# A change to a kernel

A Trainium2 kernel in raw Bass. Each change is traced through the code before it is run; then its result is given, and at the end why.

## The inputs

The reference program's inputs, by name, type and shape:

~~~text
x: float32 [16, 512, 512]
ctx_768: float32 [16, 120, 384]
g_xattn: float32 [1]
g_ffn: float32 [1]
L0_xattn_Wq: float32 [512, 512]
L0_xattn_bq: float32 [512]
L0_xattn_Wk: float32 [384, 512]
L0_xattn_bk: float32 [512]
L0_xattn_Wv: float32 [384, 512]
L0_xattn_bv: float32 [512]
L0_xattn_Wo: float32 [512, 512]
L0_xattn_bo: float32 [512]
L0_ffn_weight_q: int8 [512, 512]
L0_ffn_weight_scale: float32 [512]
L0_ffn_bias: float32 [512]
~~~

## The kernel

This version passes the check below. Parts that the changes do not touch are left out, as marked.

~~~python
from contextlib import ExitStack
import numpy as np
import concourse.bass as bass
from concourse import mybir
ALU = mybir.AluOpType
ACT = mybir.ActivationFunctionType
AX = mybir.AxisListType
F32 = mybir.dt.float32
F32R = mybir.dt.float32r
BF16 = mybir.dt.bfloat16
I8 = mybir.dt.int8
I32 = mybir.dt.int32
P = 128
HEADS = 16
DH = 32
ROWG = P // DH
BANK = 512
LN_EPS = 1e-5
Q_EPS = 1e-6
Q_MAX = 127.0
MAGIC = 1.5 * 2.0 ** 23
class Batch:
    def __init__(self, half, parity):
        self.half, self.parity = half, parity
    def nth(self, per, k=0):
        return self.half * (2 * per) + (self.parity * per + k + 1)
    def after(self):
        return Batch(self.half + self.parity, 1 - self.parity)
    def before(self):
        return Batch(self.half - (1 - self.parity), 1 - self.parity)
def wait_apart(engine, semaphore, value, carrier):
    engine.wait_ge(semaphore, value)
    engine.sem_inc(carrier, 1)
def gated_layer(nc, x, ctx_t, consts_f32, consts_bf16, g_xattn, g_ffn, wq, bq, wk, bk, wv, bv, wo, bo,
                wq8, w_scale, w_bias, out):
    B, S, D = x.shape
    PAIRS, _, CT, KEYS2 = ctx_t.shape
    KEYS = KEYS2 // 2
    QT = S // P
    DT = D // P
    SCALE = float(DH) ** -0.5
# ... lines 42 to 44 left out
    with ExitStack() as ctx:
        def sb(name, shape, dt=F32):
            return ctx.enter_context(nc.sbuf_tensor(name, shape, dt))
        def ps(name, shape, dt=F32):
            return ctx.enter_context(nc.psum_tensor(name, shape, dt))
        def sem(name):
            return ctx.enter_context(nc.semaphore(name))
# ... lines 52 to 67 left out
        ln_rstd = sb("ln_rstd", [P, QT, 2])
# ... lines 69 to 77 left out
        row_max = sb("row_max", [P, QT, HEADS])
# ... lines 79 to 86 left out
        q_amax, q_xs, q_rec, q_mul = (sb(f"q_{s}", [P, QT]) for s in ("amax", "xs", "rec", "mul"))
        q_top = sb("q_top", [P, QT])
        cen = [sb(f"cen{i}", [P, D]) for i in range(2)]
# ... lines 90 to 92 left out
        scores = ps("scores", [P, ROWG, BANK])
        pv_ps, sum_ps = ps("pv_ps", [P, BANK]), ps("sum_ps", [P, BANK])
        bank_a, bank_b = ps("bank_a", [P, BANK]), ps("bank_b", [P, BANK])
# ... lines 96 to 110 left out
        xt_hi_done, x_split = sem("xt_hi_done"), sem("x_split")
        k_done, k_hi_done, k_split = sem("k_done"), sem("k_hi_done"), sem("k_split")
        q_done, q_hi_done, q_split = sem("q_done"), sem("q_hi_done"), sem("q_split")
        v_done, v_ready = sem("v_done"), sem("v_ready")
        a_done, max_done = sem("a_done"), sem("max_done")
# ... lines 116 to 126 left out
        proj_done, x1_ready = sem("proj_done"), sem("x1_ready")
        x1_stats, x1_mean, x1_neg = sem("x1_stats"), sem("x1_mean"), sem("x1_neg")
        x1_pool = sem("x1_pool")
        cen_ready = sem("cen_ready")
        quant_steps = sem("quant_steps")
        scaled = sem("scaled")
        z_ready = sem("z_ready")
        z_turned, zt_ready = sem("z_turned"), sem("zt_ready")
        ffn_done, u_ready = sem("ffn_done"), sem("u_ready")
        x1b_ready = sem("x1b_ready")
        out_ready = sem("out_ready")
        dve_waits, pool_waits = sem("dve_waits"), sem("pool_waits")
        block = ctx.enter_context(nc.Block())
        FIRST, LAST = Batch(0, 0), Batch(PAIRS - 1, 1)
        SECOND, THIRD = FIRST.after(), FIRST.after().after()
        LAST2, LAST3 = LAST.before(), LAST.before().before()
        LOOPS = PAIRS - 2
# ... lines 144 to 146 left out
        CONSTS = 13
        PER_Q, PER_K = 12, 12
        QUADS = [slice(r * DH, (r + 1) * DH) for r in range(ROWG)]
        def keys_of(b):
            return slice(b.parity * KEYS, (b.parity + 1) * KEYS)
        @block.sync
        def _(sp):
            def load_x(b, t):
                sp.dma_start(x_in[b.parity][:, t], x_v[b.half * 2 + b.parity, t]).then_inc(x_landed[b.parity][t], 16)
            def store(b, t):
                sp.wait_ge(out_ready, b.nth(QT, t))
                sp.dma_start(out_v[b.half * 2 + b.parity, t], x1[:, t]).then_inc(out_stored[t], 16)
            def load_ctx(pair):
                sp.dma_start(ctx_sb[:], ctx_t[pair]).then_inc(ctx_landed, 16)
            def stack_q(n, g):
                sp.wait_ge(q_split, n.nth(DT, 2 * g + 1))
                for r in range(ROWG):
                    heads = slice(2 * g * ROWG + r, 2 * (g + 1) * ROWG, ROWG)
                    for rows, part in ((QUADS[0], q_hi), (QUADS[1], q_lo), (QUADS[2], q_hi)):
                        sp.dma_start(q_stack[rows, heads].bitcast(F32),
                                     part[QUADS[r]].bitcast(F32)).then_inc(q_stacked[g], 16)
# ... lines 168 to 207 left out
            def step(i, n, f, tail=True, pair_of_n=None, new_pair=None):
                last = i.before()
                def next_x(t):
                    if f:
                        sp.wait_ge(xb_ready, i.nth(QT, t))
                        load_x(f, t)
                if tail:
                    store(last, 1)
                next_x(0)
                if tail:
                    store(last, 2)
                next_x(1)
                if n:
                    stack_q(n, 0)
                if tail:
                    store(last, 3)
                next_x(2)
                if n:
                    sp.wait_ge(s_done, i.nth(DT, 3))
                    if pair_of_n is not None:
                        sp.wait_ge(k_split, pair_of_n * DT + DT)
                    stack_k(n)
                next_x(3)
                if n:
                    stack_q(n, 1)
                if new_pair is not None:
                    sp.wait_ge(v_done, n.nth(1))
                    load_ctx(new_pair)
                if n:
                    stack_max(n)
                store(i, 0)
# ... lines 239 to 253 left out
        def _(pe):
            PASSES = 3
# ... lines 256 to 259 left out
            def turn_x(n, t, bank):
                pe.wait_ge(xn_ready, n.nth(QT, t))
                for c in range(DT):
                    ins = pe.transpose(bank[:, c * P:(c + 1) * P], xn[t % 2][:, c * P:(c + 1) * P], ident_f[:])
                ins.then_inc(x_turned, 1)
            def project_q(n, j, bank, tiles=range(DT)):
                cols = slice(j * P, (j + 1) * P)
                for c in tiles:
                    ins = three(bank[:], (wq_hi[:, c, cols], wq_lo[:, c, cols]), (xt_hi[:, c], xt_lo[:, c]),
                                c == 0, c == DT - 1)
                if tiles[-1] == DT - 1:
                    ins.then_inc(q_done, 1)
            def project_k(j, bank):
                for c in range(CT):
                    ins = pe.matmul(bank[:, 0:KEYS2], wk_sb[:, c, j * P:(j + 1) * P], ctx_sb[:, c],
                                    start=c == 0, stop=c == CT - 1)
                ins.then_inc(k_done, 1)
            def project_v(n, bank):
                for c in range(CT):
                    ins = pe.matmul(bank[0:KEYS, :], ctx_sb[:, c, keys_of(n)], wv_sb[:, c],
                                    start=c == 0, stop=c == CT - 1)
                ins.then_inc(v_done, 1)
            def scores_by_query(n, j):
                pe.wait_ge(q_stacked[j // 2], n.nth(1) * (16 * PER_Q))
                if j == 0:
                    pe.wait_ge(k_stacked, n.nth(1) * (16 * PER_K))
                for half in range(2):
                    if j > 0:
                        pe.wait_ge(max_done, n.nth(2 * DT, 2 * (j - 1) + half))
                    for t in range(QT):
                        for r in (2 * half, 2 * half + 1):
                            h = j * ROWG + r
                            ins = pe.matmul(scores[:, r, t * KEYS:(t + 1) * KEYS], q_stack[0:3 * DH, h, t * P:(t + 1) * P],
                                            k_stack[0:3 * DH, h], start=True, stop=True)
                    ins.then_inc(a_done, 1)
            def turn_max(n, bank):
                pe.wait_ge(max_split, n.nth(2, 1))
# ... lines 297 to 300 left out
            def scores_by_key(i, j):
                if j == 0:
                    pe.wait_ge(max_stacked, i.nth(1) * 32)
                else:
                    pe.wait_ge(p_ready, i.nth(DT, j - 1))
                for r in range(ROWG):
                    h = j * ROWG + r
                    ins = pe.matmul(scores[0:KEYS, r], k_stack[:, h], q_stack[:, h], start=True, stop=True)
                ins.then_inc(s_done, 1)
            def attend(i, j):
                pe.wait_ge(p_ready, i.nth(DT, j))
                if j > 0:
                    pe.wait_ge(o_copied, i.nth(DT, j - 1))
                    pe.wait_ge(log_done, i.nth(DT, j - 1))
                for r in range(ROWG):
                    g = slice(r * DH, (r + 1) * DH)
                    h = slice((j * ROWG + r) * DH, (j * ROWG + r + 1) * DH)
                    pe.matmul(pv_ps[g, :], v_sb[0:KEYS, h], probs[0:KEYS, r], start=True, stop=True)
                for r in range(ROWG):
                    g = slice(r * DH, (r + 1) * DH)
                    ins = pe.matmul(sum_ps[g, :], ones_f[0:KEYS, :], probs[0:KEYS, r], start=True, stop=True)
                ins.then_inc(pv_done, 1)
# ... lines 323 to 328 left out
            def turn_z(i, t, bank):
                pe.wait_ge(z_ready, i.nth(QT, t))
                turned = bank[:, 0:D // 2].bitcast(BF16)
                for c in range(DT):
                    ins = pe.transpose(turned[:, c * P:(c + 1) * P], z_b[t % 2][:, c * P:(c + 1) * P], ident_b[:])
                ins.then_inc(z_turned, 1)
            def quantised_layer(i, t, bank):
                pe.wait_ge(zt_ready, i.nth(QT, t))
                for c in range(DT):
                    ins = pe.matmul(bank[:], zt[t % 2][:, c], w8_b[:, c], start=c == 0, stop=c == DT - 1)
                ins.then_inc(ffn_done, 1)
            def step(i, n, f, tail=True, new_pair=None):
                last = i.before() if tail else None
# ... lines 342 to 344 left out
                if n:
                    pe.wait_ge(x_split, n.nth(QT, 3))
                    project_q(n, 0, bank_b, range(DT // 2))
                else:
                    pe.wait_ge(u_ready, last.nth(QT, 0))
                scores_by_key(i, 1)
                attend(i, 0)
                if n:
                    project_q(n, 0, bank_b, range(DT // 2, DT))
                if tail:
                    pe.wait_ge(u_ready, last.nth(QT, 1))
                    turn_z(last, 2, bank_a)
                scores_by_key(i, 2)
                attend(i, 1)
                if tail:
                    quantised_layer(last, 2, bank_a)
                if n:
                    pe.wait_ge(q_split, n.nth(DT, 0))
                    project_q(n, 1, bank_b)
                scores_by_key(i, 3)
                attend(i, 2)
                if tail:
                    pe.wait_ge(u_ready, last.nth(QT, 2))
                    turn_z(last, 3, bank_a)
                if n:
                    pe.wait_ge(q_split, n.nth(DT, 1))
                    project_v(n, bank_b)
                attend(i, 3)
                if tail:
                    quantised_layer(last, 3, bank_a)
                if n:
                    pe.wait_ge(v_ready, n.nth(1))
                    project_q(n, 2, bank_b)
                    if tail:
                        pe.wait_ge(u_ready, last.nth(QT, 3))
                    project_q(n, 3, bank_a)
                pe.wait_ge(o_split, i.nth(DT, 3))
                project_o(i, 0, pv_ps)
                project_o(i, 1, sum_ps)
                if n:
                    scores_by_query(n, 0)
                    pe.wait_ge(q_split, n.nth(DT, 2))
                project_o(i, 2, bank_b)
                if n:
                    scores_by_query(n, 1)
                    pe.wait_ge(q_split, n.nth(DT, 3))
                project_o(i, 3, bank_a)
                if n:
                    scores_by_query(n, 2)
                if f:
                    pe.wait_ge(x1_ready, i.nth(QT, 1))
                    turn_x(f, 0, sum_ps)
                    pe.wait_ge(x1_ready, i.nth(QT, 2))
                    turn_x(f, 1, bank_b)
                if n:
                    scores_by_query(n, 3)
                pe.wait_ge(x1_ready, i.nth(QT, 0))
                turn_z(i, 0, pv_ps)
                if f:
                    pe.wait_ge(x_split, f.nth(QT, 0))
                    turn_x(f, 2, sum_ps)
                pe.wait_ge(x1_ready, i.nth(QT, 3))
                if n:
                    turn_max(n, bank_a)
                quantised_layer(i, 0, pv_ps)
                if f:
                    pe.wait_ge(x_split, f.nth(QT, 1))
                turn_z(i, 1, bank_b)
                if f:
                    pe.wait_ge(u_ready, i.nth(QT, 0))
                    turn_x(f, 3, pv_ps)
                if new_pair is not None:
                    pe.wait_ge(max_copied, n.nth(1))
                    pe.wait_ge(ctx_landed, new_pair * 16 + 16)
                    project_k(0, bank_a)
                    pe.wait_ge(zt_ready, i.nth(QT, 1))
                    project_k(1, bank_b)
                    pe.wait_ge(k_split, new_pair * DT + 1)
                    project_k(2, bank_a)
# ... lines 424 to 428 left out
            turn_x(FIRST, 1, bank_a)
            pe.wait_ge(x_split, 1)
            turn_x(FIRST, 2, bank_b)
            pe.wait_ge(x_split, 2)
            turn_x(FIRST, 3, bank_a)
            pe.wait_ge(ctx_landed, 16)
# ... lines 435 to 485 left out
        def _(act):
            def normalise(n, t):
                act.wait_ge(x_pool, n.nth(3 * QT, 3 * t + 2))
                act.activation(xn[t % 2][:], x_in[n.parity][:, t], ACT.Identity, scale=ln_rstd[:, t, 0:1],
                               bias=ln_shift[:, t:t + 1]).then_inc(xn_ready, 1)
            def high_x(n, t, bank):
                act.wait_ge(x_turned, n.nth(QT, t))
                act.activation(xt_hi[:, :, t * P:(t + 1) * P], bank[:].rearrange("p (c s) -> p c s", c=DT),
                               ACT.Copy).then_inc(xt_hi_done, 1)
            def high_k(pair, j, bank):
                act.wait_ge(k_done, pair * DT + (j + 1))
                act.activation(k_hi[:, j], bank[:, 0:KEYS2], ACT.Identity, bias=bk_c[:, j:j + 1]).then_inc(k_hi_done, 1)
            def high_q(n, j, bank):
                act.wait_ge(q_done, n.nth(DT, j))
                if j == 2:
                    act.wait_ge(q_stacked[0], n.nth(1) * (16 * PER_Q))
                act.activation(q_hi[:, j % 2], bank[:], ACT.Identity, bias=bq_c[:, j:j + 1]).then_inc(q_hi_done, 1)
            def copy_max(n, bank):
                act.wait_ge(max_turned, n.nth(1))
                act.activation(neg_max_t[:], bank[0:2 * HEADS], ACT.Copy).then_inc(max_copied, 1)
            def exponentials(i, j):
                act.wait_ge(s_done, i.nth(DT, j))
                if j > 0:
                    act.wait_ge(pv_done, i.nth(DT, j - 1))
                act.activation(probs[0:KEYS], scores[0:KEYS], ACT.Exp, scale=SCALE).then_inc(p_ready, 1)
            def log_sums(i, j):
                act.wait_ge(pv_done, i.nth(DT, j))
                if j > 0:
                    act.wait_ge(o_norm, i.nth(DT, j - 1))
                act.activation(inv_sum[:], sum_ps[:], ACT.Ln).then_inc(log_done, 1)
            def invert_sums(i, j):
                act.wait_ge(log_done, i.nth(DT, j))
                act.activation(inv_sum[:], inv_sum[:], ACT.Exp, scale=-1.0).then_inc(inv_ready, 1)
            def high_o(i, j):
                act.wait_ge(o_norm, i.nth(DT, j))
                act.activation(o_hi[:, j], on[j % 2][:], ACT.Copy).then_inc(o_hi_done, 1)
            def centre(i, t):
                act.wait_ge(x1_neg, i.nth(QT, t))
                if t >= 2:
                    act.wait_ge(z_ready, i.nth(QT, t - 2))
                act.activation(cen[t % 2][:], x1[:, t], ACT.Identity, bias=neg_mean[:, t:t + 1]).then_inc(cen_ready, 1)
            def integers(i, t):
                act.wait_ge(scaled, i.nth(QT, t))
                act.activation(z_b[t % 2][:], cen[t % 2][:], ACT.Copy, bias=-MAGIC).then_inc(z_ready, 1)
            def copy_zt(i, t, bank):
                act.wait_ge(z_turned, i.nth(QT, t))
                act.activation(zt[t % 2][:].rearrange("p c s -> p (c s)"), bank[:, 0:D // 2].bitcast(BF16),
                               ACT.Copy).then_inc(zt_ready, 1)
            def step(i, n, f, tail=True, new_pair=None):
                last = i.before() if tail else None
                exponentials(i, 0)
                if tail:
                    integers(last, 2)
                    centre(last, 3)
                log_sums(i, 0)
                exponentials(i, 1)
                invert_sums(i, 0)
                if n:
                    high_q(n, 0, bank_b)
                if tail:
                    copy_zt(last, 2, bank_a)
                high_o(i, 0)
                if tail:
                    integers(last, 3)
                log_sums(i, 1)
                exponentials(i, 2)
                invert_sums(i, 1)
                if n:
                    high_q(n, 1, bank_b)
                high_o(i, 1)
                log_sums(i, 2)
                exponentials(i, 3)
                invert_sums(i, 2)
                if tail:
                    copy_zt(last, 3, bank_a)
                high_o(i, 2)
                log_sums(i, 3)
                invert_sums(i, 3)
                high_o(i, 3)
                if n:
                    high_q(n, 2, bank_b)
                    high_q(n, 3, bank_a)
                if f:
                    normalise(f, 0)
                    normalise(f, 1)
                centre(i, 0)
                centre(i, 1)
                if f:
                    high_x(f, 0, sum_ps)
                    high_x(f, 1, bank_b)
                    normalise(f, 2)
                integers(i, 0)
                copy_zt(i, 0, pv_ps)
                if f:
                    normalise(f, 3)
                    high_x(f, 2, sum_ps)
                if n:
                    copy_max(n, bank_a)
                centre(i, 2)
                integers(i, 1)
                copy_zt(i, 1, bank_b)
                if f:
                    high_x(f, 3, pv_ps)
                if new_pair is not None:
                    for j, bank in enumerate((bank_a, bank_b, bank_a, bank_b)):
                        high_k(new_pair, j, bank)
# ... lines 592 to 632 left out
            step(LAST2, LAST, None)
            step(LAST, None, None)
            integers(LAST, 2)
            centre(LAST, 3)
            copy_zt(LAST, 2, bank_b)
            integers(LAST, 3)
            copy_zt(LAST, 3, bank_b)
        @block.vector
        def _(dve):
            def x_statistics(n, t):
                dve.wait_ge(x_landed[n.parity][t], (n.half + 1) * 16)
                dve.bn_stats(ln_stats[:, t, 0], x_in[n.parity][:, t]).then_inc(x_stats, 1)
                wait_apart(dve, x_stats, n.nth(QT, t), dve_waits)
                dve.bn_aggr(ln_mv[:, t, 0], ln_stats[:, t, 0]).then_inc(x_mean, 1)
            def low_x(n, t, bank):
                dve.wait_ge(xt_hi_done, n.nth(QT, t))
                cols = slice(t * P, (t + 1) * P)
                dve.tensor_tensor(xt_lo[:, :, cols], bank[:].rearrange("p (c s) -> p c s", c=DT),
                                  xt_hi[:, :, cols].bitcast(F32), ALU.subtract).then_inc(x_split, 1)
            def low_k(pair, j, bank):
                dve.wait_ge(k_hi_done, pair * DT + (j + 1))
                dve.scalar_tensor_tensor(out=k_lo[:, j], in0=bank[:, 0:KEYS2], scalar=bk_c[:, j:j + 1],
                                         in1=k_hi[:, j].bitcast(F32), op0=ALU.add, op1=ALU.subtract).then_inc(k_split, 1)
            def low_q(n, j, bank):
                dve.wait_ge(q_hi_done, n.nth(DT, j))
                dve.scalar_tensor_tensor(out=q_lo[:, j % 2], in0=bank[:], scalar=bq_c[:, j:j + 1],
                                         in1=q_hi[:, j % 2].bitcast(F32), op0=ALU.add, op1=ALU.subtract).then_inc(q_split, 1)
            def bias_v(n, bank):
                dve.wait_ge(v_done, n.nth(1))
                if n is not FIRST:
                    dve.wait_ge(pv_done, n.before().nth(DT, 3))
                dve.tensor_tensor(v_sb[0:KEYS], bank[0:KEYS], bv_r[0:KEYS], ALU.add).then_inc(v_ready, 1)
            def maxima(n, j):
                for half in range(2):
                    heads = slice(j * ROWG + 2 * half, j * ROWG + 2 * half + 2)
                    dve.wait_ge(a_done, n.nth(2 * DT, 2 * j + half))
                    dve.tensor_reduce(row_max[:, :, heads].rearrange("p t r -> p r t"),
                                      scores[:, 2 * half:2 * half + 2, 0:QT * KEYS].rearrange("p r (t k) -> p r t k", t=QT),
                                      AX.X, ALU.max).then_inc(max_done, 1)
            def split_maxima(n):
                dve.wait_ge(max_done, n.nth(2 * DT, 2 * DT - 1))
                dve.tensor_scalar(neg_max[:, :, 0], row_max[:], -1.0, None, ALU.mult).then_inc(max_split, 1)
                dve.wait_ge(max_split, n.nth(2, 0))
                dve.scalar_tensor_tensor(out=neg_max[:, :, 1], in0=row_max[:], scalar=-1.0,
                                         in1=neg_max[:, :, 0].bitcast(F32), op0=ALU.mult,
                                         op1=ALU.subtract).then_inc(max_split, 1)
            def copy_o(i, j):
                dve.wait_ge(pv_done, i.nth(DT, j))
                if j >= 2:
                    dve.wait_ge(o_split, i.nth(DT, j - 2))
                dve.tensor_copy(on[j % 2][:], pv_ps[:]).then_inc(o_copied, 1)
            def normalise_o(i, j):
                dve.wait_ge(o_copied, i.nth(DT, j))
                dve.wait_ge(inv_ready, i.nth(DT, j))
                dve.tensor_tensor(on[j % 2][:], on[j % 2][:], inv_sum[:], ALU.mult).then_inc(o_norm, 1)
            def residual(i, t, bank):
                dve.wait_ge(proj_done, i.nth(QT, t))
                dve.wait_ge(xb_ready, i.nth(QT, t))
                dve.tensor_tensor(x1[:, t], bank[:], x1[:, t], ALU.add).then_inc(x1_ready, 1)
                dve.wait_ge(x1_ready, i.nth(QT, t))
                dve.bn_stats(ln_stats[:, t, 1], x1[:, t]).then_inc(x1_stats, 1)
                wait_apart(dve, x1_stats, i.nth(QT, t), dve_waits)
                dve.bn_aggr(ln_mv[:, t, 1], ln_stats[:, t, 1]).then_inc(x1_mean, 1)
                dve.wait_ge(x1_mean, i.nth(QT, t))
                dve.tensor_scalar(neg_mean[:, t:t + 1], ln_mv[:, t, 1, 0:1], -1.0, None, ALU.mult).then_inc(x1_neg, 1)
            def quantise(i, t):
                col = slice(t, t + 1)
                def done(k):
                    dve.wait_ge(quant_steps, i.nth(5 * QT, 5 * t + k))
                dve.wait_ge(cen_ready, i.nth(QT, t))
                dve.tensor_reduce(q_amax[:, col], cen[t % 2][:], AX.X, ALU.max,
                                  apply_absolute_value=True).then_inc(quant_steps, 1)
                done(0)
                dve.wait_ge(x1_pool, i.nth(2 * QT, 2 * t + 1))
                dve.tensor_scalar(q_top[:, col], q_amax[:, col], ln_rstd[:, t, 1:2], Q_EPS, ALU.mult,
                                  ALU.max).then_inc(quant_steps, 1)
                done(1)
                dve.reciprocal(q_rec[:, col], q_top[:, col]).then_inc(quant_steps, 1)
                dve.tensor_scalar(q_xs[:, col], q_top[:, col], 1.0 / Q_MAX, None, ALU.mult).then_inc(quant_steps, 1)
                done(3)
                dve.tensor_scalar(q_mul[:, col], q_rec[:, col], ln_rstd[:, t, 1:2], Q_MAX, ALU.mult,
                                  ALU.mult).then_inc(quant_steps, 1)
                done(4)
                dve.tensor_scalar(cen[t % 2][:], cen[t % 2][:], q_mul[:, col], MAGIC, ALU.mult,
                                  ALU.add).then_inc(scaled, 1)
            def dequantise(i, t, bank, first=False):
                dve.wait_ge(ffn_done, i.nth(QT, t))
                if t == 1:
                    dve.wait_ge(out_ready, i.nth(QT, 0))
                elif t >= 2:
                    dve.wait_ge(out_ready, i.nth(QT, t - 2))
                elif not first:
                    dve.wait_ge(out_ready, i.before().nth(QT, 2))
                dve.scalar_tensor_tensor(out=u_sb[t % 2][:], in0=bank[:], scalar=q_xs[:, t:t + 1], in1=gws_r[:],
                                         op0=ALU.mult, op1=ALU.mult).then_inc(u_ready, 1)
            def step(i, n, f, tail=True, new_pair=None):
                last = i.before() if tail else None
                first = not tail
                if tail:
                    quantise(last, 2)
                    dequantise(last, 1, bank_a)
                if tail:
                    quantise(last, 3)
                copy_o(i, 0)
                normalise_o(i, 0)
                if n:
                    low_q(n, 0, bank_b)
                copy_o(i, 1)
                normalise_o(i, 1)
                if tail:
                    dequantise(last, 2, bank_a)
                if n:
                    low_q(n, 1, bank_b)
                if f:
                    x_statistics(f, 0)
                copy_o(i, 2)
                normalise_o(i, 2)
                if f:
                    x_statistics(f, 1)
                if n:
                    bias_v(n, bank_b)
                copy_o(i, 3)
                normalise_o(i, 3)
# ... lines 756 to 760 left out
                if f:
                    x_statistics(f, 2)
                residual(i, 0, pv_ps)
                residual(i, 1, sum_ps)
                if n:
                    maxima(n, 0)
                residual(i, 2, bank_b)
                if n:
                    maxima(n, 1)
                quantise(i, 0)
                residual(i, 3, bank_a)
                if n:
                    maxima(n, 2)
                if f:
                    low_x(f, 0, sum_ps)
                    x_statistics(f, 3)
                if n:
                    maxima(n, 3)
                    split_maxima(n)
                if f:
                    low_x(f, 1, bank_b)
                quantise(i, 1)
                dequantise(i, 0, pv_ps, first)
                if f:
                    low_x(f, 2, sum_ps)
                    low_x(f, 3, pv_ps)
                if new_pair is not None:
                    for j, bank in enumerate((bank_a, bank_b, bank_a, bank_b)):
                        low_k(new_pair, j, bank)
# ... lines 790 to 801 left out
            low_q(FIRST, 0, bank_b)
            low_q(FIRST, 1, bank_a)
            low_q(FIRST, 2, bank_b)
            maxima(FIRST, 0)
            low_q(FIRST, 3, bank_a)
            dve.wait_ge(gates_ready, 1)
            dve.wait_ge(wo_landed, 16)
            dve.tensor_scalar(wo_stage, wo_stage, gates[:, 0:1], None, ALU.mult).then_inc(wo_gated, 1)
            maxima(FIRST, 1)
            bias_v(FIRST, bank_b)
            for t in range(QT):
                x_statistics(SECOND, t)
            maxima(FIRST, 2)
            maxima(FIRST, 3)
            split_maxima(FIRST)
            low_x(SECOND, 0, pv_ps)
            low_x(SECOND, 1, sum_ps)
            low_x(SECOND, 2, pv_ps)
# ... lines 820 to 833 left out
            step(LAST3, LAST2, LAST)
            step(LAST2, LAST, None)
            step(LAST, None, None)
            quantise(LAST, 2)
            dequantise(LAST, 1, bank_a)
            quantise(LAST, 3)
            dequantise(LAST, 2, bank_a)
            dequantise(LAST, 3, bank_a)
        @block.gpsimd
        def _(pool):
            def x_rstd(n, t):
                wait_apart(pool, x_mean, n.nth(QT, t), pool_waits)
                pool.tensor_scalar(ln_var[:, t, 0:1], ln_mv[:, t, 0, 1:2], LN_EPS, 1.0, ALU.add, ALU.mult).then_inc(x_pool, 1)
                pool.wait_ge(x_pool, n.nth(3 * QT, 3 * t))
                pool.tensor_tensor(ln_rstd[:, t, 0:1], ln_var[:, t, 0:1], half_neg[:], ALU.pow).then_inc(x_pool, 1)
                wait_apart(pool, x_pool, n.nth(3 * QT, 3 * t + 1), pool_waits)
                pool.tensor_scalar(ln_shift[:, t:t + 1], ln_mv[:, t, 0, 0:1], ln_rstd[:, t, 0:1], -1.0, ALU.mult,
                                   ALU.mult).then_inc(x_pool, 1)
            def x1_rstd(i, t):
                wait_apart(pool, x1_mean, i.nth(QT, t), pool_waits)
                pool.tensor_scalar(ln_var[:, t, 1:2], ln_mv[:, t, 1, 1:2], LN_EPS, 1.0, ALU.add, ALU.mult).then_inc(x1_pool, 1)
                pool.wait_ge(x1_pool, i.nth(2 * QT, 2 * t))
                pool.tensor_tensor(ln_rstd[:, t, 1:2], ln_var[:, t, 1:2], half_neg[:], ALU.pow).then_inc(x1_pool, 1)
            def bias_x(i, t, first):
                pool.wait_ge(xn_ready, i.nth(QT, t))
                if not first:
                    pool.wait_ge(out_stored[t], i.before().nth(1) * 16)
                pool.tensor_tensor(x1[:, t], x_in[i.parity][:, t], gbo_r[:], ALU.add).then_inc(xb_ready, 1)
            def low_o(i, j):
                pool.wait_ge(o_hi_done, i.nth(DT, j))
                pool.tensor_tensor(o_lo[:, j], on[j % 2][:], o_hi[:, j].bitcast(F32), ALU.subtract).then_inc(o_split, 1)
            def bias_x1(i, t):
                pool.wait_ge(cen_ready, i.nth(QT, t))
                pool.tensor_tensor(x1[:, t], x1[:, t], gbias_r[:], ALU.add).then_inc(x1b_ready, 1)
            def add_out(i, t):
                pool.wait_ge(x1b_ready, i.nth(QT, t))
                pool.wait_ge(u_ready, i.nth(QT, t))
                pool.tensor_tensor(x1[:, t], x1[:, t], u_sb[t % 2][:], ALU.add).then_inc(out_ready, 1)
            def step(i, n, f, tail=True, new_pair=None):
                last = i.before() if tail else None
                first = not tail
                if tail:
                    bias_x1(last, 2)
                bias_x(i, 0, first)
                if tail:
                    add_out(last, 1)
                    bias_x1(last, 3)
                    add_out(last, 2)
                low_o(i, 0)
                bias_x(i, 1, first)
                low_o(i, 1)
                if tail:
                    add_out(last, 3)
                bias_x(i, 2, first)
                low_o(i, 2)
                if f:
                    x_rstd(f, 0)
                low_o(i, 3)
                bias_x(i, 3, first)
                if f:
                    x_rstd(f, 1)
                    x_rstd(f, 2)
                x1_rstd(i, 0)
                x1_rstd(i, 1)
                bias_x1(i, 0)
                x1_rstd(i, 2)
                if f:
                    x_rstd(f, 3)
                x1_rstd(i, 3)
                bias_x1(i, 1)
                add_out(i, 0)
            pool.wait_ge(rows_ready, 1)
            for t in range(QT):
# ... lines 907 to 929 left out
def kernel(x, ctx_768, g_xattn, g_ffn, L0_xattn_Wq, L0_xattn_bq, L0_xattn_Wk, L0_xattn_bk, L0_xattn_Wv, L0_xattn_bv,
# ... lines 931 to 937 left out
    B, KEYS, DC = ctx_768.shape
# ... lines 939 to 948 left out
    aps = {n: nc.dram_tensor(f"in_{n}", a.shape, mybir.dt.from_np(a.dtype), kind="ExternalInput").ap()
           for n, a in arrays.items()}
    aps["out"] = nc.dram_tensor("out_x", x.shape, F32, kind="ExternalOutput").ap()
# ... lines 952 to 955 left out
~~~

## The check

Each version is built for the chip and then run in the instruction-level simulator with its race detector on. The run must end, and the outputs must be finite and agree with the reference within bounds. A version can fail by a data race, a semaphore race, a deadlock, NaN or inf, wrong values, a read of memory that it has not written, or a refusal by the build. The simulator fills memory that was never written with NaN and refuses most reads of bytes that still belong to an earlier tile.

## Change 1, to the kernel above

~~~diff
--- before.py
+++ after.py
@@ -128,7 +128,7 @@
         x1_stats, x1_mean, x1_neg = sem("x1_stats"), sem("x1_mean"), sem("x1_neg")
         x1_pool = sem("x1_pool")
         cen_ready = sem("cen_ready")
-        quant_steps = sem("quant_steps")
+        quant_steps = [sem(f"quant_steps{p}") for p in range(2)]
         scaled = sem("scaled")
         z_ready = sem("z_ready")
         z_turned, zt_ready = sem("z_turned"), sem("zt_ready")
@@ -214,22 +214,22 @@
                 if tail:
                     store(last, 1)
                 next_x(0)
+                next_x(1)
+                if n:
+                    stack_q(n, 0)
                 if tail:
                     store(last, 2)
-                next_x(1)
-                if n:
-                    stack_q(n, 0)
-                if tail:
-                    store(last, 3)
-                next_x(2)
                 if n:
                     sp.wait_ge(s_done, i.nth(DT, 3))
                     if pair_of_n is not None:
                         sp.wait_ge(k_split, pair_of_n * DT + DT)
                     stack_k(n)
+                if tail:
+                    store(last, 3)
+                next_x(2)
+                if n:
+                    stack_q(n, 1)
                 next_x(3)
-                if n:
-                    stack_q(n, 1)
                 if new_pair is not None:
                     sp.wait_ge(v_done, n.nth(1))
                     load_ctx(new_pair)
@@ -274,11 +274,12 @@
                     ins = pe.matmul(bank[:, 0:KEYS2], wk_sb[:, c, j * P:(j + 1) * P], ctx_sb[:, c],
                                     start=c == 0, stop=c == CT - 1)
                 ins.then_inc(k_done, 1)
-            def project_v(n, bank):
-                for c in range(CT):
+            def project_v(n, bank, tiles=range(CT)):
+                for c in tiles:
                     ins = pe.matmul(bank[0:KEYS, :], ctx_sb[:, c, keys_of(n)], wv_sb[:, c],
                                     start=c == 0, stop=c == CT - 1)
-                ins.then_inc(v_done, 1)
+                if tiles[-1] == CT - 1:
+                    ins.then_inc(v_done, 1)
             def scores_by_query(n, j):
                 pe.wait_ge(q_stacked[j // 2], n.nth(1) * (16 * PER_Q))
                 if j == 0:
@@ -345,9 +346,9 @@
                 if n:
                     pe.wait_ge(x_split, n.nth(QT, 3))
                     project_q(n, 0, bank_b, range(DT // 2))
-                else:
+                scores_by_key(i, 1)
+                if tail:
                     pe.wait_ge(u_ready, last.nth(QT, 0))
-                scores_by_key(i, 1)
                 attend(i, 0)
                 if n:
                     project_q(n, 0, bank_b, range(DT // 2, DT))
@@ -356,20 +357,22 @@
                     turn_z(last, 2, bank_a)
                 scores_by_key(i, 2)
                 attend(i, 1)
-                if tail:
-                    quantised_layer(last, 2, bank_a)
                 if n:
                     pe.wait_ge(q_split, n.nth(DT, 0))
                     project_q(n, 1, bank_b)
                 scores_by_key(i, 3)
                 attend(i, 2)
                 if tail:
+                    quantised_layer(last, 2, bank_a)
+                if n:
+                    pe.wait_ge(q_split, n.nth(DT, 1))
+                    project_v(n, bank_b, range(CT - 1))
+                attend(i, 3)
+                if tail:
                     pe.wait_ge(u_ready, last.nth(QT, 2))
                     turn_z(last, 3, bank_a)
                 if n:
-                    pe.wait_ge(q_split, n.nth(DT, 1))
-                    project_v(n, bank_b)
-                attend(i, 3)
+                    project_v(n, bank_b, range(CT - 1, CT))
                 if tail:
                     quantised_layer(last, 3, bank_a)
                 if n:
@@ -398,26 +401,25 @@
                     turn_x(f, 1, bank_b)
                 if n:
                     scores_by_query(n, 3)
-                pe.wait_ge(x1_ready, i.nth(QT, 0))
-                turn_z(i, 0, pv_ps)
                 if f:
                     pe.wait_ge(x_split, f.nth(QT, 0))
                     turn_x(f, 2, sum_ps)
                 pe.wait_ge(x1_ready, i.nth(QT, 3))
                 if n:
                     turn_max(n, bank_a)
+                turn_z(i, 0, pv_ps)
+                if f:
+                    pe.wait_ge(x_split, f.nth(QT, 1))
+                    turn_x(f, 3, bank_b)
                 quantised_layer(i, 0, pv_ps)
                 if f:
-                    pe.wait_ge(x_split, f.nth(QT, 1))
-                turn_z(i, 1, bank_b)
-                if f:
-                    pe.wait_ge(u_ready, i.nth(QT, 0))
-                    turn_x(f, 3, pv_ps)
+                    pe.wait_ge(x_split, f.nth(QT, 2))
+                turn_z(i, 1, sum_ps)
                 if new_pair is not None:
                     pe.wait_ge(max_copied, n.nth(1))
                     pe.wait_ge(ctx_landed, new_pair * 16 + 16)
                     project_k(0, bank_a)
-                    pe.wait_ge(zt_ready, i.nth(QT, 1))
+                    pe.wait_ge(x_split, f.nth(QT, 3))
                     project_k(1, bank_b)
                     pe.wait_ge(k_split, new_pair * DT + 1)
                     project_k(2, bank_a)
@@ -536,9 +538,8 @@
                 exponentials(i, 0)
                 if tail:
                     integers(last, 2)
-                    centre(last, 3)
+                exponentials(i, 1)
                 log_sums(i, 0)
-                exponentials(i, 1)
                 invert_sums(i, 0)
                 if n:
                     high_q(n, 0, bank_b)
@@ -547,20 +548,20 @@
                 high_o(i, 0)
                 if tail:
                     integers(last, 3)
+                exponentials(i, 2)
                 log_sums(i, 1)
-                exponentials(i, 2)
                 invert_sums(i, 1)
+                high_o(i, 1)
                 if n:
                     high_q(n, 1, bank_b)
-                high_o(i, 1)
+                exponentials(i, 3)
                 log_sums(i, 2)
-                exponentials(i, 3)
                 invert_sums(i, 2)
-                if tail:
-                    copy_zt(last, 3, bank_a)
                 high_o(i, 2)
                 log_sums(i, 3)
                 invert_sums(i, 3)
+                if tail:
+                    copy_zt(last, 3, bank_a)
                 high_o(i, 3)
                 if n:
                     high_q(n, 2, bank_b)
@@ -575,17 +576,18 @@
                     high_x(f, 1, bank_b)
                     normalise(f, 2)
                 integers(i, 0)
-                copy_zt(i, 0, pv_ps)
+                centre(i, 2)
                 if f:
                     normalise(f, 3)
                     high_x(f, 2, sum_ps)
                 if n:
                     copy_max(n, bank_a)
-                centre(i, 2)
+                copy_zt(i, 0, pv_ps)
+                if f:
+                    high_x(f, 3, bank_b)
                 integers(i, 1)
-                copy_zt(i, 1, bank_b)
-                if f:
-                    high_x(f, 3, pv_ps)
+                centre(i, 3)
+                copy_zt(i, 1, sum_ps)
                 if new_pair is not None:
                     for j, bank in enumerate((bank_a, bank_b, bank_a, bank_b)):
                         high_k(new_pair, j, bank)
@@ -633,7 +635,6 @@
             step(LAST2, LAST, None)
             step(LAST, None, None)
             integers(LAST, 2)
-            centre(LAST, 3)
             copy_zt(LAST, 2, bank_b)
             integers(LAST, 3)
             copy_zt(LAST, 3, bank_b)
@@ -662,16 +663,16 @@
                 if n is not FIRST:
                     dve.wait_ge(pv_done, n.before().nth(DT, 3))
                 dve.tensor_tensor(v_sb[0:KEYS], bank[0:KEYS], bv_r[0:KEYS], ALU.add).then_inc(v_ready, 1)
-            def maxima(n, j):
-                for half in range(2):
-                    heads = slice(j * ROWG + 2 * half, j * ROWG + 2 * half + 2)
-                    dve.wait_ge(a_done, n.nth(2 * DT, 2 * j + half))
-                    dve.tensor_reduce(row_max[:, :, heads].rearrange("p t r -> p r t"),
-                                      scores[:, 2 * half:2 * half + 2, 0:QT * KEYS].rearrange("p r (t k) -> p r t k", t=QT),
-                                      AX.X, ALU.max).then_inc(max_done, 1)
-            def split_maxima(n):
+            def maxima(n, j, half):
+                heads = slice(j * ROWG + 2 * half, j * ROWG + 2 * half + 2)
+                dve.wait_ge(a_done, n.nth(2 * DT, 2 * j + half))
+                dve.tensor_reduce(row_max[:, :, heads].rearrange("p t r -> p r t"),
+                                  scores[:, 2 * half:2 * half + 2, 0:QT * KEYS].rearrange("p r (t k) -> p r t k", t=QT),
+                                  AX.X, ALU.max).then_inc(max_done, 1)
+            def split_max_high(n):
                 dve.wait_ge(max_done, n.nth(2 * DT, 2 * DT - 1))
                 dve.tensor_scalar(neg_max[:, :, 0], row_max[:], -1.0, None, ALU.mult).then_inc(max_split, 1)
+            def split_max_low(n):
                 dve.wait_ge(max_split, n.nth(2, 0))
                 dve.scalar_tensor_tensor(out=neg_max[:, :, 1], in0=row_max[:], scalar=-1.0,
                                          in1=neg_max[:, :, 0].bitcast(F32), op0=ALU.mult,
@@ -689,31 +690,38 @@
                 dve.wait_ge(proj_done, i.nth(QT, t))
                 dve.wait_ge(xb_ready, i.nth(QT, t))
                 dve.tensor_tensor(x1[:, t], bank[:], x1[:, t], ALU.add).then_inc(x1_ready, 1)
+            def x1_statistics(i, t):
                 dve.wait_ge(x1_ready, i.nth(QT, t))
                 dve.bn_stats(ln_stats[:, t, 1], x1[:, t]).then_inc(x1_stats, 1)
+            def x1_moments(i, t):
                 wait_apart(dve, x1_stats, i.nth(QT, t), dve_waits)
                 dve.bn_aggr(ln_mv[:, t, 1], ln_stats[:, t, 1]).then_inc(x1_mean, 1)
+            def x1_negate(i, t):
                 dve.wait_ge(x1_mean, i.nth(QT, t))
                 dve.tensor_scalar(neg_mean[:, t:t + 1], ln_mv[:, t, 1, 0:1], -1.0, None, ALU.mult).then_inc(x1_neg, 1)
-            def quantise(i, t):
-                col = slice(t, t + 1)
-                def done(k):
-                    dve.wait_ge(quant_steps, i.nth(5 * QT, 5 * t + k))
+            def quant_step(i, t, k):
+                dve.wait_ge(quant_steps[t % 2], i.nth(5 * QT // 2, 5 * (t // 2) + k))
+            def quant_max(i, t):
                 dve.wait_ge(cen_ready, i.nth(QT, t))
-                dve.tensor_reduce(q_amax[:, col], cen[t % 2][:], AX.X, ALU.max,
-                                  apply_absolute_value=True).then_inc(quant_steps, 1)
-                done(0)
+                dve.tensor_reduce(q_amax[:, t:t + 1], cen[t % 2][:], AX.X, ALU.max,
+                                  apply_absolute_value=True).then_inc(quant_steps[t % 2], 1)
+            def quant_top(i, t):
+                quant_step(i, t, 0)
                 dve.wait_ge(x1_pool, i.nth(2 * QT, 2 * t + 1))
-                dve.tensor_scalar(q_top[:, col], q_amax[:, col], ln_rstd[:, t, 1:2], Q_EPS, ALU.mult,
-                                  ALU.max).then_inc(quant_steps, 1)
-                done(1)
-                dve.reciprocal(q_rec[:, col], q_top[:, col]).then_inc(quant_steps, 1)
-                dve.tensor_scalar(q_xs[:, col], q_top[:, col], 1.0 / Q_MAX, None, ALU.mult).then_inc(quant_steps, 1)
-                done(3)
-                dve.tensor_scalar(q_mul[:, col], q_rec[:, col], ln_rstd[:, t, 1:2], Q_MAX, ALU.mult,
-                                  ALU.mult).then_inc(quant_steps, 1)
-                done(4)
-                dve.tensor_scalar(cen[t % 2][:], cen[t % 2][:], q_mul[:, col], MAGIC, ALU.mult,
+                dve.tensor_scalar(q_top[:, t:t + 1], q_amax[:, t:t + 1], ln_rstd[:, t, 1:2], Q_EPS, ALU.mult,
+                                  ALU.max).then_inc(quant_steps[t % 2], 1)
+            def quant_scale(i, t):
+                quant_step(i, t, 1)
+                dve.reciprocal(q_rec[:, t:t + 1], q_top[:, t:t + 1]).then_inc(quant_steps[t % 2], 1)
+                dve.tensor_scalar(q_xs[:, t:t + 1], q_top[:, t:t + 1], 1.0 / Q_MAX, None,
+                                  ALU.mult).then_inc(quant_steps[t % 2], 1)
+            def quant_factor(i, t):
+                quant_step(i, t, 3)
+                dve.tensor_scalar(q_mul[:, t:t + 1], q_rec[:, t:t + 1], ln_rstd[:, t, 1:2], Q_MAX, ALU.mult,
+                                  ALU.mult).then_inc(quant_steps[t % 2], 1)
+            def quant_round(i, t):
+                quant_step(i, t, 4)
+                dve.tensor_scalar(cen[t % 2][:], cen[t % 2][:], q_mul[:, t:t + 1], MAGIC, ALU.mult,
                                   ALU.add).then_inc(scaled, 1)
             def dequantise(i, t, bank, first=False):
                 dve.wait_ge(ffn_done, i.nth(QT, t))
@@ -725,30 +733,39 @@
                     dve.wait_ge(out_ready, i.before().nth(QT, 2))
                 dve.scalar_tensor_tensor(out=u_sb[t % 2][:], in0=bank[:], scalar=q_xs[:, t:t + 1], in1=gws_r[:],
                                          op0=ALU.mult, op1=ALU.mult).then_inc(u_ready, 1)
+            def quantise_last_two(b):
+                quant_max(b, 2)
+                quant_max(b, 3)
+                quant_top(b, 2)
+                quant_top(b, 3)
+                quant_scale(b, 2)
+                quant_scale(b, 3)
+                quant_factor(b, 2)
+                quant_factor(b, 3)
+                quant_round(b, 2)
+                dequantise(b, 1, bank_a)
+                quant_round(b, 3)
             def step(i, n, f, tail=True, new_pair=None):
                 last = i.before() if tail else None
                 first = not tail
                 if tail:
-                    quantise(last, 2)
-                    dequantise(last, 1, bank_a)
-                if tail:
-                    quantise(last, 3)
+                    quantise_last_two(last)
                 copy_o(i, 0)
                 normalise_o(i, 0)
                 if n:
                     low_q(n, 0, bank_b)
                 copy_o(i, 1)
                 normalise_o(i, 1)
-                if tail:
-                    dequantise(last, 2, bank_a)
                 if n:
                     low_q(n, 1, bank_b)
                 if f:
                     x_statistics(f, 0)
                 copy_o(i, 2)
+                if tail:
+                    dequantise(last, 2, bank_a)
+                if f:
+                    x_statistics(f, 1)
                 normalise_o(i, 2)
-                if f:
-                    x_statistics(f, 1)
                 if n:
                     bias_v(n, bank_b)
                 copy_o(i, 3)
@@ -761,29 +778,60 @@
                 if f:
                     x_statistics(f, 2)
                 residual(i, 0, pv_ps)
+                x1_statistics(i, 0)
+                x1_moments(i, 0)
+                x1_negate(i, 0)
                 residual(i, 1, sum_ps)
-                if n:
-                    maxima(n, 0)
+                x1_statistics(i, 1)
+                if n:
+                    maxima(n, 0, 0)
+                x1_moments(i, 1)
+                if n:
+                    maxima(n, 0, 1)
+                x1_negate(i, 1)
                 residual(i, 2, bank_b)
-                if n:
-                    maxima(n, 1)
-                quantise(i, 0)
+                x1_statistics(i, 2)
+                if n:
+                    maxima(n, 1, 0)
+                x1_moments(i, 2)
+                if n:
+                    maxima(n, 1, 1)
+                x1_negate(i, 2)
+                quant_max(i, 0)
+                if f:
+                    x_statistics(f, 3)
+                quant_top(i, 0)
                 residual(i, 3, bank_a)
-                if n:
-                    maxima(n, 2)
+                quant_scale(i, 0)
+                x1_statistics(i, 3)
+                quant_factor(i, 0)
+                if n:
+                    maxima(n, 2, 0)
+                quant_round(i, 0)
+                x1_moments(i, 3)
+                if n:
+                    maxima(n, 2, 1)
+                x1_negate(i, 3)
                 if f:
                     low_x(f, 0, sum_ps)
-                    x_statistics(f, 3)
-                if n:
-                    maxima(n, 3)
-                    split_maxima(n)
+                if n:
+                    maxima(n, 3, 0)
+                    maxima(n, 3, 1)
+                    split_max_high(n)
+                quant_max(i, 1)
+                if n:
+                    split_max_low(n)
                 if f:
                     low_x(f, 1, bank_b)
-                quantise(i, 1)
+                quant_top(i, 1)
+                if f:
+                    low_x(f, 2, sum_ps)
+                quant_scale(i, 1)
+                quant_factor(i, 1)
+                quant_round(i, 1)
+                if f:
+                    low_x(f, 3, bank_b)
                 dequantise(i, 0, pv_ps, first)
-                if f:
-                    low_x(f, 2, sum_ps)
-                    low_x(f, 3, pv_ps)
                 if new_pair is not None:
                     for j, bank in enumerate((bank_a, bank_b, bank_a, bank_b)):
                         low_k(new_pair, j, bank)
@@ -802,18 +850,23 @@
             low_q(FIRST, 0, bank_b)
             low_q(FIRST, 1, bank_a)
             low_q(FIRST, 2, bank_b)
-            maxima(FIRST, 0)
+            maxima(FIRST, 0, 0)
+            maxima(FIRST, 0, 1)
             low_q(FIRST, 3, bank_a)
             dve.wait_ge(gates_ready, 1)
             dve.wait_ge(wo_landed, 16)
             dve.tensor_scalar(wo_stage, wo_stage, gates[:, 0:1], None, ALU.mult).then_inc(wo_gated, 1)
-            maxima(FIRST, 1)
+            maxima(FIRST, 1, 0)
+            maxima(FIRST, 1, 1)
             bias_v(FIRST, bank_b)
             for t in range(QT):
                 x_statistics(SECOND, t)
-            maxima(FIRST, 2)
-            maxima(FIRST, 3)
-            split_maxima(FIRST)
+            maxima(FIRST, 2, 0)
+            maxima(FIRST, 2, 1)
+            maxima(FIRST, 3, 0)
+            maxima(FIRST, 3, 1)
+            split_max_high(FIRST)
+            split_max_low(FIRST)
             low_x(SECOND, 0, pv_ps)
             low_x(SECOND, 1, sum_ps)
             low_x(SECOND, 2, pv_ps)
@@ -834,9 +887,7 @@
             step(LAST3, LAST2, LAST)
             step(LAST2, LAST, None)
             step(LAST, None, None)
-            quantise(LAST, 2)
-            dequantise(LAST, 1, bank_a)
-            quantise(LAST, 3)
+            quantise_last_two(LAST)
             dequantise(LAST, 2, bank_a)
             dequantise(LAST, 3, bank_a)
         @block.gpsimd
@@ -874,33 +925,35 @@
                 first = not tail
                 if tail:
                     bias_x1(last, 2)
+                    add_out(last, 1)
                 bias_x(i, 0, first)
                 if tail:
-                    add_out(last, 1)
                     bias_x1(last, 3)
-                    add_out(last, 2)
                 low_o(i, 0)
                 bias_x(i, 1, first)
                 low_o(i, 1)
-                if tail:
-                    add_out(last, 3)
-                bias_x(i, 2, first)
                 low_o(i, 2)
+                if tail:
+                    add_out(last, 2)
                 if f:
                     x_rstd(f, 0)
                 low_o(i, 3)
-                bias_x(i, 3, first)
+                bias_x(i, 2, first)
                 if f:
                     x_rstd(f, 1)
+                if tail:
+                    add_out(last, 3)
+                if f:
                     x_rstd(f, 2)
                 x1_rstd(i, 0)
+                bias_x(i, 3, first)
                 x1_rstd(i, 1)
                 bias_x1(i, 0)
                 x1_rstd(i, 2)
                 if f:
                     x_rstd(f, 3)
+                bias_x1(i, 1)
                 x1_rstd(i, 3)
-                bias_x1(i, 1)
                 add_out(i, 0)
             pool.wait_ge(rows_ready, 1)
             for t in range(QT):
~~~

### Trace

1. Hunks in order.
 - `quant_steps`: one semaphore becomes two, by tile parity.
 - SP: stores of `last`, `next_x`, `stack_q`, `stack_k` reordered.
 - PE: `project_v` split (bank_b); the `u_ready` wait for `last` tile 0 is moved; `quantised_layer(last, 2)` and `turn_z(last, 3)` come later (bank_a); `turn_x(f, 3)` goes pv_ps to bank_b; `turn_z(i, 1)` goes bank_b to sum_ps; `project_k(1)` has another wait.
 - ACT: `exponentials` before `log_sums`; `centre(·, 3)` now in its own step; `copy_zt` and `high_x` reordered.
 - DVE: `maxima`, `split_maxima`, `residual` and `quantise` cut into pieces and interleaved.
 - Pool: `bias_x`, `add_out`, `bias_x1`, `x_rstd` reordered.

2. Do the split counts hold? QT=4, so `5 * QT // 2` is 10. Each parity gets two tiles of five increments: max, top, rec, xs, mul. First batch, t=0: waits at 1, 2, 4, 5. t=2: 6, 7, 9, 10. Second batch, t=0: 11, 12, 14, 15; third batch (half 1) starts at 21. LAST, t=3 ends at 20·(PAIRS−1)+20. Tiles 2 and 3 interleave in `quantise_last_two`, but on separate semaphores, so no wait can be met by the neighbour. The factor's k=3 wait covers both the reciprocal and `q_xs`. Exact.

3. Other counters need tile order. `x1_stats`, `x1_mean`, `x1_neg`, `cen_ready`, `scaled`, `xt_hi_done` and `x_split` all run 0,1,2,3. Pool issues `bias_x` 0..3, `x1_rstd` 0..3, `x_rstd` 0..3, `bias_x1` 0,1 then 2,3, and `add_out` 0 then 1,2,3. `max_done` runs (0,0), (0,1), (1,0) and so on, matching `2 * j + half`. No index is out of turn.

4. pv_ps: the removed block took `pe.wait_ge(u_ready, i.nth(QT, 0))` with it. Can `attend(i, 0)` overwrite pv_ps under `dequantise(last, 0, pv_ps)`? The new `if tail: pe.wait_ge(u_ready, last.nth(QT, 0))` stands directly before `attend(i, 0)`. With tail false, the prologue's pv_ps tiles are covered by `x_split, n.nth(QT, 3)`. `turn_z(i, 0, pv_ps)` lost its x1_ready 0 wait but follows the one at tile 3, which is larger.

5. sum_ps: `turn_x(f, 2)` is read by `high_x` and `low_x`; `x_split, f.nth(QT, 2)` is waited before `turn_z(i, 1, sum_ps)`. Without f, the last reader is `residual(i, 1)`, covered by x1_ready 3. Next writer is `attend` of the following step. Has `copy_zt(i, 1, sum_ps)` finished? That attend waits `p_ready`, raised by `exponentials(·, 0)`, behind `copy_zt` in ACT's queue; the Trainium skill's PSUM page says ScalarE's queue is strict FIFO. Ordered.

6. bank_b: `turn_x(f, 3, bank_b)` follows `x_split, f.nth(QT, 1)`, so tile 1's readers are done. The next user is `project_k(1)`, after `x_split` for tile 3, or `project_q(n, 0, bank_b)`, which waits the same value under its new name n. The release of the last K tile is in omitted PE lines the diff leaves alone. `new_pair` steps need a non-None f: `load_ctx(new_pair)` follows `v_done` of n, and the new pair serves f; the calls themselves are left out.

7. bank_a: `turn_z(last, 2)` waits u_ready 1; `quantised_layer(last, 2)` waits zt_ready 2; `dequantise(last, 2)` raises u_ready 2, waited before `turn_z(last, 3)`; then zt_ready 3 and u_ready 3 before `project_q(n, 3)`. The split V accumulation stays open in bank_b while attend writes pv_ps and sum_ps and `turn_z` writes bank_a. The skill's PSUM page confines a `first_mm` clear to its own bank, so the partial V sum survives. CT is 3, as the context width is 384: tiles 0 and 1 give no increment, tile 2 gives the one `v_done`; the start is at c=0 only.

8. SBUF reuse. `centre(i, 2)` rewrites cen[0] after `integers(i, 0)`, whose z_ready it waits; `centre(i, 3)` does the same with cen[1] and tile 1. `x1_neg` at tile 3 is raised before it is needed. z_b[0] is rewritten by `integers(last, 2)` only after `copy_zt(last, 0)` had z_turned. zt[0] is rewritten by `copy_zt(last, 2)` after scaled(last, 2), behind `dequantise(last, 0)` on DVE, hence after ffn_done. xn[0] is rewritten by `normalise(f, 2)` after `high_x(f, 0)`, xn[1] by `normalise(f, 3)` after `high_x(f, 1)`.

9. Same-engine reads on DVE: stats to aggregate, aggregate to negate, and each quantise step keep their completion waits. `split_max_low` keeps its wait. `dequantise` reads `q_xs`, proved complete by the chain mul, round, integers, matmul, ffn_done. No stale read is found.

10. Attention-half deadlock? ACT's `exponentials(i, 1)` needs s_done 1 and pv_done 0; PE issues both before anything needing log_done 0. Likewise `exponentials(i, 3)` needs pv_done 2, and attend 2 needs log_done 1, already issued. DVE's `copy_o(i, 2)` precedes `dequantise(last, 2)`; PE's `quantised_layer(last, 2)` follows attend 2, so ffn_done arrives. Attend 3 needs p_ready 3, o_copied 2 and log_done 2. `copy_zt(last, 3)` needs `turn_z(last, 3)`, after attend 3 and u_ready 2. No cycle.

11. SP loop: `store(last, 3)` needs `add_out(last, 3)`, which follows `bias_x(i, 2)` and `x_rstd(f, 1)`. `bias_x(i, 2)` needs out_stored 2, issued earlier by SP. `x_rstd(f, 1)` needs x load 1, also earlier. `x_statistics(f, 2)` needs `next_x(2)` after that store, so u_ready(last, 3) must precede it on DVE. The unprinted DVE lines sit just before it and are untouched; the old SP also had `store(last, 3)` ahead of `next_x(2)`. This join is not fully visible.

12. `x_statistics(f, 3)` now precedes `residual(i, 3)`. It needs load 3, xb_ready 3, `bias_x(i, 3)`, which follows `x1_rstd(i, 0)`; `x1_moments(i, 0)` is earlier on DVE. `stack_q(n, 1)` ahead of that load needs the last q_split, whose low_q lines are unprinted.

13. Tail chain: `low_x(f, 2)` needs `normalise(f, 3)` ahead of `high_x(f, 2)` on ACT, thus load 3, done. `low_x(f, 3)` needs `copy_max` (max_split 2, earlier on DVE), `copy_zt(i, 0)`, and `turn_x(f, 3)` behind x_split 1. `quantised_layer(i, 0)` follows and feeds `dequantise(i, 0)`, which DVE reaches after `low_x(f, 3)`. `turn_z(i, 1)` needs round 1, already issued. Everything advances.

14. SP reuse: `stack_q(n, 0)` overwrites heads 0..7 after q_split 1, from `project_q(n, 1)`, behind `scores_by_key(i, 2)` on PE. Heads 8..15 follow s_done 3. After LAST, `quantise_last_two(LAST)` finds cen_ready 3 from inside the step, so the dropped `centre(LAST, 3)` leaves four increments per batch.

15. Forecast: no fault follows from the printed lines. The riskiest new access is `turn_z(i, 1, sum_ps)`, closed by the x_split wait at tile 2 before it and by `p_ready` after `copy_zt` behind it. The remaining doubt is the omitted step lines.

Verdict before the run: it passes the check (chance of passing: 87 in 100).

### Result

The version failed with a data race.

~~~text
PsumBankConflict: PSUM bank conflict (core 0): PE WRITE(bank_a) and the earlier DVE READ(bank_a) both use PSUM bank 6, partitions 0-31, and nothing orders them: the earlier instruction is DVE instruction #1260 and engine PE is only synchronized with DVE instructions through #1259.
Prior Instruction I-4488 : DVE TensorScalarPtr wait:S[out_ready]>=58 out=[dt.float32@u_sb1_set:[[512, 128], [1, 512]]] in=[dt.float32@bank_a_set:[[512, 128], [1, 512]], dt.float32@q_xs_set+3:[[4, 128], [1, 1]], dt.float32@gws_r_set:[[512, 128], [1, 512]]] op0=AluOpType.mult reverse0=False op1=AluOpType.mult reverse1=False apply_transpose=False is_tensor_scalar_addr=False is_scalar_tensor_tensor=True is_tensor_tensor_scan=False negate_second_output=False  update:S[u_ready]++1
Current Instruction I-2569 :  PE Matmult out=[dt.float32@bank_a_set:[[512, 128], [1, 512]]] in=[dt.float32r@wo_hi_set:[[2048, 128], [1, 512]], dt.float32r@o_hi_set+384:[[2048, 128], [1, 128]]] start_tensor_calc=True stop_tensor_calc=False tile_size=(128, 128) tile_position=(0, 0) 
~~~

## Trying a fix

The DVE read is `dequantise(last, 3, bank_a)`: `u_sb1`, `q_xs` offset 3, and out_ready 58 = 8·7 + 2, hence `last` is Batch(7, 0). The PE write is `project_o(i, 3, bank_a)`, from o_hi offset 384. The message fits `step(LAST, None, None)`, where the wait for `last.nth(QT, 3)` is skipped, being inside `if n:`. There PE has only o_split 3, which reaches DVE through o_norm 3; the read, #1260, likely stands in the left-out lines after `normalise_o(i, 3)`. The old Pool order put `add_out(last, 3)`, which waits u_ready 3, before `low_o(i, 2)`, so o_split 3 covered the read. The change moves it after `low_o(i, 3)`. PE must wait for the read itself; hoisting its wait keeps the new Pool order. The printed uses of the other banks show no such gap.

~~~diff
--- before.py
+++ after.py
@@ -379,6 +379,7 @@
                     pe.wait_ge(v_ready, n.nth(1))
                     project_q(n, 2, bank_b)
-                    if tail:
-                        pe.wait_ge(u_ready, last.nth(QT, 3))
+                if tail:
+                    pe.wait_ge(u_ready, last.nth(QT, 3))
+                if n:
                     project_q(n, 3, bank_a)
                 pe.wait_ge(o_split, i.nth(DT, 3))
~~~

With `n` absent, PE now waits for `dequantise(last, 3)` before any `project_o`, so bank_a is free. Steps with `n` keep their order. The wait can be met: `quantised_layer(last, 3)` is already issued, and out_ready for tile 1 comes from `add_out(last, 1)`, early in Pool's step. No count changes. The remaining risk is a second fault in the rest of the last step or in the left-out epilogue, which the first one hid. Chance of passing: 88 in 100.

The patched version passed the check.

The pass confirms that PE's own wait orders the read before the write; it does not prove the left-out lines, and the patched version was not run on a chip. The patch cures the fault and keeps the new Pool order. In the last step it gives up the freedom to start `project_o(i, 0, pv_ps)` before `dequantise(last, 3)` ends; a wait directly before `project_o(i, 3, bank_a)` would keep that. The printed part of DVE's step holds no `dequantise(last, 3)` up to `normalise_o(i, 3)`, so it comes later; its exact place is inferred.

## Why change 1 failed

A wait under `if n:` orders nothing in a step where `n` is None, and the kernel before the change has the same `if n:`. What protected bank_a there was transitive: Pool's queue put `low_o(i, 3)` behind `add_out(last, 3)`, so its increment of `o_split` also vouched for the dequantise.

A chip is exposed too (not run): the Trainium skill's PSUM page says the hardware does not arbitrate, a TensorE write beside a VectorE read of one bank and quadrant raises `PSUM_COLLISION`, and such reads mostly return wrong data.

The trace in hindsight. Step 7 went wrong. It closed bank_a with "then zt_ready 3 and u_ready 3 before `project_q(n, 3)`", which holds only where `n` is set. The printed calls include `step(LAST, None, None)`, where neither that projection nor its wait exists.

Step 1 listed the Pool reorder, but steps 3 and 11 tested it only for counter order and progress. No step asked what `o_split` had implied through Pool's queue. Step 11 noted that the tile 3 dequantise lies in unprinted DVE lines; their gap comes after `normalise_o(i, 3)`, which was reason to doubt that `o_split` alone covers it. Step 15's forecast that no fault follows from the printed lines, and its choice of `turn_z(i, 1, sum_ps)` as the riskiest access, were therefore wrong: the lost order could be seen in printed PE and Pool lines.

To carry over. When an instruction that waits on a semaphore moves behind another on its queue, list what the second one's increment used to prove to other engines. Then check each bank's next writer in the steps where `n` or `f` is None, because waits inside those branches vanish.
